# Softmax attention with a linear-memory branch, then a mixture of experts

A Trainium2 kernel in raw Bass, and a series of changes to it. Each change is traced through the code, then its result is given.

The kernel is hand-synchronised: each engine has its own queue, and every queue but sync's walks `slots()`, the pairs (i, u) with i in `ITERATIONS` and u in 0..15, and semaphores order the queues. For each of the 16 head groups the tensor queue first computes scores for the row maximum in `ps_max`, and two iterations later computes the scores again into the two banks of `ps_score`, which the scalar queue turns into `probs` with Exp. `value_product` multiplies `probs` into `ps_o` once four more Exps are done. Most other work is filed in `TIMETABLE` under a slot, and stages that need a bank of `ps_gen` take turns numbered by `bank_turns`, released through `taken_a` and `taken_v`. The expert features left after the `expert` stages, and the down projections, follow after the slots.

## The inputs

The reference program's inputs, by name, type and shape:

~~~text
L0_attn_hidden_states: float32 [4, 512, 256]
L0_attn_Wq: float32 [256, 256]
L0_attn_Wk: float32 [256, 256]
L0_attn_Wv: float32 [256, 256]
L0_attn_Wo: float32 [256, 256]
L0_attn_gate: float32 [1, 16, 1, 1]
L0_ffn_gate_weight: float32 [8, 256]
L0_ffn_w_gate: float32 [8, 176, 256]
L0_ffn_w_up: float32 [8, 176, 256]
L0_ffn_w_down: float32 [8, 256, 176]
L0_ffn_sw_gate: float32 [352, 256]
L0_ffn_sw_up: float32 [352, 256]
L0_ffn_sw_down: float32 [256, 352]
~~~

## The kernel

This version passes the check below. Parts that the changes do not touch are left out, as marked.

~~~python
from contextlib import ExitStack
import concourse.bass as bass
import numpy as np
from concourse import mybir
F32 = mybir.dt.float32
BF16 = mybir.dt.bfloat16
F16 = mybir.dt.float16
ALU = mybir.AluOpType
ACT = mybir.ActivationFunctionType
AX_X = mybir.AxisListType.X
P = 128
B, S, H = 4, 512, 256
HEADS, D = 16, 16
TILES = S // P
HC = H // P
HG = 4
GB = HEADS // HG
NG = B * GB
UNITS = HG * TILES
SCALE = D ** -0.5
EPS = 1e-5
PASSES = ((0, 0), (0, 1), (1, 0))
E, F, FS = 8, 176, 352
FALL = E * F + FS
NF = -(-FALL // P)
NFR = E * F // P
Q_PARTS = (0, 0, 0, 1, 1, 2)
K_PARTS = (0, 1, 2, 0, 1, 0)
KS = len(Q_PARTS) * D
RING = 6
LAG = 32
VALUE_LAG = 6
PAIRS = RING // 2
STACK_INC = 16 * 2 * len(Q_PARTS)
NFS = NF - NFR
HRING = RING * HG
WSCALE = 256.0
SCORE_RING = 2
MAX_RING = 5 - SCORE_RING
LATE_FOR_SCALAR = ("q0", "q1", "k0", "k1", "v0", "v1", "ct0", "ct1", "kt0", "kt1")
LATE_FOR_VECTOR = ("wo0", "wo1")
WPIECES = 4
ROUNDS = (range(0, B - 1), range(B - 1, B))
FEATURES = [(b, f) for b in range(B) for f in [*range(NFR, NF), *range(NFR)]]
EARLY_AT = [(NG + 2, v) for v in (3, 5, 8, 10, 12, 14)] + [(NG + 3, v) for v in (0, 4, 6, 8, 11, 14)] + [(NG + 4, v) for v in (2, 5, 9)]
EARLY = len(EARLY_AT)
def routed_index(n):
    b, f = FEATURES[n]
    return b * NFR + f
def frows(f):
    return min(P, FALL - f * P)
PROJECT = {
    "q0": (0, 14), "q1": (1, 1), "rotate_q": (1, 1), "k0": (1, 9), "split1_q.0": (1, 9), "split1_q.1": (1, 10), "resid_q": (1, 10),
    "k1": (1, 12), "split2_q.0": (1, 12), "split3_q.0": (1, 12), "split2_q.1": (1, 13), "split3_q.1": (1, 13),
    "rotate_k": (1, 13), "exp_q.0": (1, 14), "exp_q.1": (1, 15), "v0": (2, 0), "relu_q.0": (2, 2), "relu_q.1": (2, 4),
    "split1_k.0": (2, 7), "split1_k.1": (2, 8), "resid_k": (2, 8), "feat_q": (2, 8),
    "split2_k.0": (2, 10), "split3_k.0": (2, 10), "split2_k.1": (2, 11), "split3_k.1": (2, 11),
    "exp_k.0": (2, 12), "exp_k.1": (2, 13), "relu_k.0": (2, 14), "relu_k.1": (2, 15), "feat_k": (3, 0),
    "v1": (3, 4), "kt0": (3, 8), "kt1": (3, 14),
    "memory": (4, 3), "mem0": (4, 5), "mem1": (4, 8), "mem2": (4, 10), "mem3": (4, 12),
}
PROJECT_SECOND = PROJECT | {"q0": (1, 1)}
BEFORE = ("q0", "q1", "rotate_q", "split1_q.0", "split1_q.1", "k0", "resid_q.0", "resid_q.1", "split2_q.0", "split2_q.1",
          "k1", "split3_q.0", "split3_q.1", "rotate_k", "split1_k.0", "split1_k.1", "resid_k.0", "resid_k.1",
          "split2_k.0", "split2_k.1", "split3_k.0", "split3_k.1", "exp_q", "relu_q", "v0", "v1")
PROJECT_FIRST = {"feat_q": (4, 0), "exp_k": (4, 0), "relu_k": (4, 0), "feat_k": (4, 3), "kt0": (4, 5), "kt1": (4, 6),
                 "memory": (4, 11), "mem0": (4, 13), "mem1": (4, 14), "mem2": (4, 15), "mem3": (5, 1)}
FINISH = {"ct0": (0, 8), "ct1": (0, 10), "wo0": (0, 13), "wo1": (1, 0), "ln_sqrt": (1, 3), "ln_apply": (1, 5),
          "xt0": (1, 9), "x_high0": (1, 11), "xt1": (1, 12), "x_high1": (1, 14), "logits": (2, 0)}
FINISH_LAST = FINISH
MAXT = (1, 2)
GROUP = {"o_out": (1, 4), "ot": (1, 6)}
WEIGHTS = {("w_high", 0): ((13, 3), (13, 7), (13, 11), (13, 15)), ("w_low", 0): ((14, 1), (14, 5), (14, 9), (14, 13)),
           ("w_high", 1): ((15, 5), (15, 8), (15, 11), (15, 14)), ("w_low", 1): ((16, 0), (16, 1), (16, 3), (16, 7)),
           ("w_high", 2): ((20, 4), (20, 6), (20, 8), (20, 10)), ("w_low", 2): ((20, 5), (20, 7), (20, 9), (20, 11))}
ROUTING = {("centre", 0): (16, 8), ("expert_exp", 0): (16, 10), ("weigh", 0): (16, 12),
           ("cwt", 0): (17, 8), ("cwt", 1): (17, 10), ("cwt", 2): (17, 12),
           ("centre", 1): (20, 0), ("expert_exp", 1): (20, 0), ("weigh", 1): (20, 3), ("cwt", 3): (20, 12)}
def timetable():
    table = {(-1, 0): [(name, 0) for name in BEFORE]}
    def put(iteration, unit, *stage):
        table.setdefault((iteration + unit // UNITS, unit % UNITS), []).append(stage)
    for b in range(B):
        for name, (i, u) in (PROJECT_FIRST, PROJECT_SECOND, PROJECT, PROJECT)[b].items():
            put(max(4 * (b - 1) - (b == 1), -4) + i, u, name, b)
        for name, (i, u) in (FINISH, FINISH, FINISH, FINISH_LAST)[b].items():
            put(4 * b + 4 + i, LAG + u, name, b)
    for (name, w), places in WEIGHTS.items():
        for p, (i, u) in enumerate(places):
            put(i, u, name, (w, p))
    for (name, r), (i, u) in ROUTING.items():
        put(i, u, name, r)
    for G in range(NG):
        put(G + MAXT[0], MAXT[1], "maxt", G)
        for name, (i, u) in GROUP.items():
            put(G + i, LAG + u, name, G)
    for n, (i, u) in enumerate(EARLY_AT):
        put(i, u, "expert", n)
    return table
def stages(i, u):
    return TIMETABLE.get((i, u), [])
ROPED = ("q0", "q1", "k0", "k1")
TO_SCALAR = ("v0", "v1", "kt0", "kt1", "ct0", "ct1")
TO_VECTOR = ("memory", "mem0", "mem1", "mem2", "mem3",
             "wo0", "wo1", "xt0", "xt1", "logits", "maxt", "ot", "cwt")
BANKED = ROPED + TO_SCALAR + TO_VECTOR
ITERATIONS = range(-1, NG + 5)
def to_scalar(s):
    return s[0] in TO_SCALAR or s[0] in ROPED and s[1] > 0
TIMETABLE = timetable()
def bank_turns():
    turn = {}
    for i in ITERATIONS:
        for u in range(UNITS):
            for s in stages(i, u):
                if s[0] in BANKED:
                    turn[s] = len(turn)
    return turn
def build_block(nc, x, xT, wqT, wkT, wvT, woT, gate, cos, sin, blockmask, ident, gwT, rank, select,
                wgT, wuT, wdT, out):
    TURN = bank_turns()
    TURNS = sorted(TURN, key=TURN.get)
    def nth(s):
        return sum(to_scalar(x) == to_scalar(s) for x in TURNS[:TURN[s] + 1])
    with ExitStack() as ctx:
        def sb(name, shape, dt=F32):
            return ctx.enter_context(nc.sbuf_tensor(name, shape, dt))
        def sem(name):
            return ctx.enter_context(nc.semaphore(name))
        banks = [ctx.enter_context(nc.psum_tensor(f"bank{n}", [P, 512], F32)) for n in range(8)]
        ps_score = banks[0:SCORE_RING]
        ps_max = banks[SCORE_RING:5]
        ps_o = banks[5]
        ps_gen = banks[6:8]
        ps_gate, ps_up, ps_cw, ps_y = banks[0:2], banks[2:4], banks[4:6], banks[6:8]
        xT_sb = sb("xT_sb", [P, B, HC, S])
        xpair = [xT_sb[:, b, :, :].rearrange("p c t -> p (c t)").bitcast(F16).rearrange("p (j c t) -> p j c t", j=2, c=HC)
                 for b in range(B)]
        xt32 = sb("xt32", [P, HC, S])
        x_sb = sb("x_sb", [P, B * TILES, H])
        wq_sb, wk_sb, wv_sb, wo_sb = (sb(n, [P, HC, H]) for n in ("wq_sb", "wk_sb", "wv_sb", "wo_sb"))
        cs_sb = sb("cs_sb", [P, 2, S])
        mask_sb = sb("mask_sb", [P, 8, D + 1])
        ident_sb = sb("ident_sb", [P, P])
        gmix = sb("gmix", [P, 4, HEADS])
        eps_sb = sb("eps_sb", [P, 1])
        work = sb("work", [P, 7168])
        prod = work[:, 0:2048].rearrange("p (k t) -> p k t", k=4)
        rot = [work[:, 2048 + 1024 * t:3072 + 1024 * t].rearrange("p (c t) -> p c t", c=HC) for t in range(2)]
        part = [[work[:, 4096 + 512 * (3 * t + j):4608 + 512 * (3 * t + j)].bitcast(BF16)
                 .rearrange("p (c t) -> p c t", c=HC) for j in range(3)] for t in range(2)]
        wpair = [work[:, 2 * FALL * w:2 * FALL * (w + 1)].bitcast(F16).rearrange("p (j n) -> p j n", j=2)
                 for w in range(2)]
        wg_sb, wu_sb = (w.rearrange("p j (c f) -> p j c f", c=HC) for w in wpair)
        linear = sb("linear", [P, 4 * HC * S])
        resid, exp_r, feat_k = (linear[:, 1024 * n:1024 * (n + 1)].rearrange("p (c t) -> p c t", c=HC) for n in range(3))
        kf_tok = linear[:, 3072:4096].rearrange("p (t f) -> p t f", t=TILES)
        w_raw = linear
        feat = [sb("feat_q", [P, HC, S])[:, :, :], feat_k]
        cwT = feat[0][0:3 * E, :, :].rearrange("p c t -> p (c t)").bitcast(BF16)
        mem_bd = sb("mem_bd", [P, 2, HC, 8 * (D + 1)])
        mem_tok = sb("mem_tok", [P, 2, TILES, H])
        rden = sb("rden", [P, 2, HC, 8])
        stack = sb("stack", [P, 2 * RING * HG * S], BF16)
        qk = stack[:, :].rearrange("p (w r h t) -> p w r h t", r=RING, w=2, h=HG)
        hid = stack[:, :].bitcast(F16).rearrange("p (n j t) -> p n j t", j=2, t=S)
        v_sb = sb("v_sb", [P, 2, TILES, HEADS, 2 * D])
        probs_w = sb("probs_w", [P, 8 * S])
        probs = probs_w[:, :].rearrange("p (n t) -> p n t", n=8)
        wpair.append(probs_w[:, 0:NF * H].bitcast(F16).rearrange("p (j n) -> p j n", j=2))
        wd_sb = wpair[2].rearrange("p j (f n) -> p j f n", f=NF)
        mx = sb("mx", [P, 2, UNITS])
        mneg = sb("mneg", [UNITS, 2, P])
        mres = sb("mres", [UNITS, P])
        mpart = [sb(f"mpart{j}", [UNITS, 2, P], BF16) for j in range(3)]
        o_sb = sb("o_sb", [P, 2, S])
        rsum = sb("rsum", [P, 2, TILES, HG])
        c_tok = sb("c_tok", [P, TILES, H])
        ct_sb = sb("ct_sb", [P, HC, S])
        stats = sb("stats", [P, TILES, 6])
        mv = sb("mv", [P, TILES, 2])
        std = sb("std", [P, 2, TILES])
        NT = B * TILES
# ... lines 184 to 219 left out
        def w_blocks(w):
            n = 2 * FALL if w < 2 else (NF - 1) * H
            edges = [n * p // WPIECES for p in range(WPIECES + 1)]
            blocks = [[(P, slice(lo, hi))] for lo, hi in zip(edges, edges[1:])]
            if w == 2:
                blocks[-1].append((frows(NF - 1), slice((NF - 1) * H, NF * H)))
            return blocks
        def split_step(of, b):
            w = int(of[0] == "k")
            cs = slice(int(of[2]), int(of[2]) + 1) if "." in of else slice(0, HC)
            return w, cs, HC * (2 * b + w) + cs.stop
        def rotate(eng, nc_eng, b, w):
            if b == 0:
                after_turn(eng, ("k1" if w else "q1", b))
            else:
                eng.wait_ge(rope_ready, 2 * b + w - 1)
            nc_eng.tensor_tensor(rot[w][:, 0, :], prod[:, 0, :], prod[:, 3, :], ALU.subtract)
            nc_eng.tensor_tensor(rot[w][:, 1, :], prod[:, 1, :], prod[:, 2, :], ALU.add).then_inc(rotated, 1)
        def feature(eng, nc_eng, b, w):
            eng.wait_ge(elu_parts, HC * (2 * b + w + 1))
            nc_eng.scalar_tensor_tensor(out=feat[w], in0=exp_r, scalar=1.0, in1=feat[w], op0=ALU.min, op1=ALU.add)\
                .then_inc(feat_ready, 1)
        def first_rest(eng, nc_eng, of, b):
            w, cs, done = split_step(of, b)
            eng.wait_ge(split1, done)
            if 2 * b + w > 0:
                eng.wait_ge(split3, done - HC)
            nc_eng.tensor_tensor(resid[:, cs, :], rot[w][:, cs, :], part[w][0][:, cs, :], ALU.subtract)\
                .then_inc(resid_ready, cs.stop - cs.start)
        def third_part(eng, nc_eng, of, b):
            w, cs, done = split_step(of, b)
            eng.wait_ge(split2, done)
            nc_eng.tensor_tensor(part[w][2][:, cs, :], resid[:, cs, :], part[w][1][:, cs, :], ALU.subtract)\
                .then_inc(split3, cs.stop - cs.start)
        def to_read(i, u, late):
            n = i * UNITS + u - 1
            before = stages(n // UNITS, n % UNITS) if n >= 0 else []
            return [s for s in before if s[0] in late] + [s for s in stages(i, u) if i < 0 or s[0] not in late]
        def slots():
            for i in ITERATIONS:
                for u in range(UNITS):
                    yield i, u
        def after_stack(eng, G):
            pair = G // 2
            eng.wait_ge(stacked[pair % PAIRS], STACK_INC * (pair // PAIRS + 1))
        def after_turn(eng, s):
            eng.wait_ge(taken_a if to_scalar(s) else taken_v, nth(s))
        block = ctx.enter_context(nc.Block())
        @block.sync
        def _(sp):
            def load_xT(b):
                sp.dma_start(xT_sb[:, b, :, :], xT[:, b * S:(b + 1) * S].rearrange("(c p) t -> p c t", p=P)).then_inc(ld_x[b], 16)
# ... lines 272 to 281 left out
            def stack_pair(pair):
                b, c = pair // HC, pair % HC
                if pair >= PAIRS:
                    sp.wait_ge(score_ready, 2 * UNITS * (pair - PAIRS + 1))
                r = 2 * (pair % PAIRS)
                for w, parts in ((0, Q_PARTS), (1, K_PARTS)):
                    for n, j in sorted(enumerate(parts), key=lambda x: x[1]):
                        sp.wait_ge((split1, split2, split3)[j], HC * (2 * b + w) + c + 1)
                        sp.dma_start(qk[n * D:(n + 1) * D, w, r:r + 2, :, :], part[w][j][:, c, :])\
                            .then_inc(stacked[pair % PAIRS], 16)
# ... lines 292 to 300 left out
            for i in range(1, NG + 1):
                G = i - 1
                sp.wait_ge(mneg_split, G + 1)
                for j in range(3):
                    sp.dma_start(qk[KS + j:KS + j + 1, 0, G % RING, :, :], mpart[j][:, G % 2, :])\
                        .then_inc(maxed[G % 2], 16)
                if i % 2 == 0 and GB <= i + 2 < NG:
                    stack_pair((i + 2) // 2)
                if i == NG - 4:
                    sp.wait_ge(ready, TURN[("memory", B - 1)] + 1)
                    sp.wait_ge(split3, HC * 2 * B)
                    sp.wait_ge(feat_ready, 2 * B)
                    sp.dma_start(w_raw[:, 0:2 * FALL].rearrange("p (c f) -> p c f", c=HC),
                                 wgT.rearrange("(c p) f -> p c f", p=P)).then_inc(ld_w[0], 16)
                if i == NG - 2:
                    sp.wait_ge(w_low, WPIECES)
                    sp.dma_start(w_raw[:, 0:2 * FALL].rearrange("p (c f) -> p c f", c=HC),
# ... lines 318 to 331 left out
        def _(pe):
            def open_turn(s):
                n = TURN[s]
                if n >= 2:
                    after_turn(pe, TURNS[n - 2])
                return ps_gen[n % 2]
            def project(dst, w, b, c):
                for k in range(HC):
                    ins = nc.tensor.matmul(dst[:, 0:S], w[:, k, c * P:(c + 1) * P],
                                           xT_sb[:, b, k, :], start=(k == 0), stop=(k == HC - 1))
                return ins
            def banked(s):
# ... lines 344 to 387 left out
                elif kind == "maxt":
                    pe.wait_ge(max_taken, UNITS * (b + 1))
                    ins = nc.tensor.transpose(g[0:UNITS, 0:P], mx[:, b % 2, :], ident_sb[:])
                elif kind == "ot":
                    pe.wait_ge(o_taken, b + 1)
# ... lines 393 to 401 left out
                    after_turn(pe, (f"ct{n}", b))
                    if b == 0 and n == 0:
                        pe.wait_ge(ld_late, 16 * 5)
                    for t in range(2):
                        for c in range(HC):
                            ins = nc.tensor.matmul(g[:, t * H:(t + 1) * H], ct_sb[:, c, (2 * n + t) * P:(2 * n + t + 1) * P],
                                                   wo_sb[:, c, :], start=(c == 0), stop=(c == HC - 1))
                elif kind == "xt":
                    pe.wait_ge(normed, b + 1)
                    for c in range(HC):
                        for t in range(2):
                            o = (c * 2 + t) * P
                            ins = nc.tensor.transpose(g[:, o:o + P], x_sb[:, b * TILES + 2 * n + t, c * P:(c + 1) * P],
                                                      ident_sb[:])
                elif kind == "cwt":
                    pe.wait_ge(cw_ready, 1 if b in ROUNDS[0] else 2)
                    for t in range(TILES):
                        ins = nc.tensor.transpose(g[0:3 * E, t * P:(t + 1) * P], cw3[:, b * TILES + t, :], ident_sb[:])
                elif kind == "logits":
                    after_turn(pe, ("xt1", b))
                    for t in range(TILES):
                        for c in range(HC):
                            ins = nc.tensor.matmul(g[:, t * E:(t + 1) * E], xt32[:, c, t * P:(t + 1) * P], gw_sb[:, c, :],
                                                   start=(c == 0), stop=(c == HC - 1))
                ins.then_inc(ready, 1)
            def feature_chunk(n):
                b, f = FEATURES[n]
                R = frows(f)
                if n == 0:
                    pe.wait_ge(w_low, 2 * WPIECES)
                if f == NFR:
                    pe.wait_ge(x_low, 2 * b + 2)
                if n >= 2:
                    pe.wait_ge(silu_done, n - 1)
                for dst, w, s in ((ps_gate[n % 2], wg_sb, gate_ready), (ps_up[n % 2], wu_sb, up_ready)):
                    if s is up_ready and n >= 2:
                        pe.wait_ge(up_taken, n - 1)
                    for c in range(HC):
                        for p, (jw, jx) in enumerate(PASSES):
                            ins = nc.tensor.matmul(dst[0:R, :], w[:, jw, c, f * P:f * P + R], xpair[b][:, jx, c, :],
                                                   start=(c == 0 and p == 0), stop=(c == HC - 1 and p == 2))
                    ins.then_inc(s, 1)
                if f < NFR:
                    m = routed_index(n)
                    if f == 0:
                        after_turn(pe, ("cwt", b))
                    if m == 1:
                        pe.wait_ge(o_taken, NG)
                    if m >= 2:
                        pe.wait_ge(hid_ready, m - 1)
                    nc.tensor.matmul(ps_cw[m % 2][:, :], sel_sb[:, f * P:(f + 1) * P], cwT[:, b * S:(b + 1) * S],
                                     start=True, stop=True).then_inc(cwb_ready, 1)
            def value_product(m):
                G, t = m // TILES, m % TILES
                b = G // GB
                pe.wait_ge(exp_done, HG * (m + 1))
                if t == 0:
                    if G % GB == 0:
                        after_turn(pe, ("v1", b))
                    if G >= 1:
                        pe.wait_ge(o_taken, G)
                for h in range(HG):
                    ins = nc.tensor.matmul(ps_o[32 * h:32 * h + 32, :], v_sb[:, b % 2, t, (G % GB) * HG + h, :],
                                           probs[:, (HG * m + h) % 8, :], start=(t == 0), stop=(t == TILES - 1))
                ins.then_inc(pv_done, 1)
            for i, u in slots():
                t, h = u // HG, u % HG
                if 0 <= i < NG:
                    if u == 0:
                        after_stack(pe, i)
                    n = UNITS * i + u
                    if n >= MAX_RING:
                        pe.wait_ge(max_taken, n - MAX_RING + 1)
                    nc.tensor.matmul(ps_max[n % MAX_RING][:, :], qk[0:KS, 0, i % RING, h, t * P:(t + 1) * P],
                                     qk[0:KS, 1, i % RING, h, :], start=True, stop=True).then_inc(max_ready, 1)
                n = UNITS * i + u - LAG
                j = n // UNITS
                t, h = n % UNITS // HG, n % HG
                if 0 <= j < NG:
                    if n % UNITS == 0:
                        pe.wait_ge(maxed[j % 2], 48 * (j // 2 + 1))
                        if j == 0:
                            pe.wait_ge(ones_ready, 1)
                    if n >= SCORE_RING:
                        pe.wait_ge(exp_done, n - SCORE_RING + 1)
                    nc.tensor.matmul(ps_score[n % SCORE_RING][:, :], qk[0:KS + 3, 1, j % RING, h, t * P:(t + 1) * P],
                                     qk[0:KS + 3, 0, j % RING, h, :], start=True, stop=True).then_inc(score_ready, 1)
                m = (n - VALUE_LAG) // HG
                if (n - VALUE_LAG) % HG == 0 and 0 <= m < NG * TILES:
                    value_product(m)
                for s in stages(i, u):
                    if s[0] in BANKED:
                        banked(s)
                    if s[0] == "expert":
                        feature_chunk(s[1])
            def down(b):
                if b == 0:
                    pe.wait_ge(w_low, 3 * WPIECES)
                pe.wait_ge(hid_low, NF * (b + 1))
                for t in range(TILES):
                    if b == B - 1:
                        dst = banks[(6, 7, 4, 5)[t]][:, 0:H]
                        if t < 2:
                            pe.wait_ge(y_taken, TILES * b - 2 + 2 * t)
                    else:
                        dst = ps_y[t // 2][:, (t % 2) * H:(t % 2 + 1) * H]
                        if t == 0:
                            if b == 0:
                                after_turn(pe, TURNS[-1])
                            else:
                                pe.wait_ge(y_taken, TILES * b)
                    for n in range(NF * b, NF * (b + 1)):
                        f = FEATURES[n][1]
                        R = frows(f)
                        for p, (jh, jw) in enumerate(PASSES):
                            ins = nc.tensor.matmul(dst, hid[0:R, n % HRING, jh, t * P:(t + 1) * P], wd_sb[0:R, jw, f, :],
                                                   start=(n == NF * b and p == 0), stop=(n == NF * (b + 1) - 1 and p == 2))
                    ins.then_inc(y_ready, 1)
            for n in range(EARLY, len(FEATURES)):
                feature_chunk(n)
                if n >= NF and n % NF == 1:
                    down(n // NF - 1)
            down(B - 1)
        @block.scalar
        def _(act):
            def banked(s):
                name, b = s
                g = ps_gen[TURN[s] % 2]
                kind, n = name.rstrip("0123"), int(name[-1])
                act.wait_ge(ready, TURN[s] + 1)
                if kind in ("q", "k"):
                    w = int(kind == "k")
                    if n == 0:
                        act.wait_ge(resid_ready, HC * (2 * b + w - 1))
                    dst, src = rot[w][:, n, :], g[:, :]
                if kind == "v":
                    if b == 0 and n == 0:
                        act.wait_ge(init_p, 1)
                    if b >= 2:
                        act.wait_ge(pv_done, GB * TILES * (b - 1))
                    dst, src = v_sb[:, b % 2, 2 * n:2 * n + 2, :, 0:D], g[:, :].rearrange("p (t h d) -> p t h d", t=2, h=HEADS)
                if kind == "kt":
                    dst, src = kf_tok[:, 2 * n:2 * n + 2, :], g[:, :].rearrange("p (t f) -> p t f", t=2)
                if kind == "ct":
                    dst, src = ct_sb[:, :, 2 * n * P:(2 * n + 2) * P], g[:, :].rearrange("p (c t) -> p c t", c=HC)
                nc.scalar.activation(dst, src, ACT.Copy).then_inc(taken_a, 1)
            def feature_chunk(n):
                R = frows(FEATURES[n][1])
                act.wait_ge(gate_ready, n + 1)
                if n >= 2:
                    act.wait_ge(up_taken, n - 1)
                elif n == 0:
                    act.wait_ge(pv_done, NG * TILES)
                nc.scalar.activation(gact[n % 2][0:R, :], ps_gate[n % 2][0:R, :], ACT.Silu, scale=1.0 / WSCALE)\
                    .then_inc(silu_done, 1)
                if n >= 1:
                    high_part(n - 1)
            def high_part(n):
                b, f = FEATURES[n]
                R = frows(f)
                if n == 0:
                    act.wait_ge(score_ready, NG * UNITS)
                if f >= NFR:
                    act.wait_ge(up_taken, n + 1)
                else:
                    act.wait_ge(hid_ready, routed_index(n) + 1)
                if n >= HRING:
                    act.wait_ge(y_ready, TILES * ((n - HRING) // NF + 1))
                nc.scalar.activation(hid[0:R, n % HRING, 0, :], hfull[n % 2][0:R, :], ACT.Copy).then_inc(hid_high, 1)
            for i, u in slots():
                n = UNITS * i + u - LAG
                if 0 <= n < NG * UNITS:
                    act.wait_ge(score_ready, n + 1)
                    if n >= 8:
                        act.wait_ge(pv_done, n // HG - 1)
                    nc.scalar.activation(probs[:, n % 8, :], ps_score[n % SCORE_RING][:, :], ACT.Exp, scale=SCALE)\
                        .then_inc(exp_done, 1)
                for s in to_read(i, u, LATE_FOR_SCALAR):
                    name, b = s
                    if name in BANKED and to_scalar(s):
                        banked(s)
                    if name == "mem0" and b == 0:
                        act.wait_ge(ld_small, 32)
                        nc.scalar.activation(gmix[:, 1, :], gmix[:, 0, :], ACT.Exp, scale=-1.0).then_inc(sigm, 1)
                    if name == "o_out":
                        act.wait_ge(pv_done, TILES * (b + 1))
                        if b >= 2:
                            act.wait_ge(ready, TURN[("ot", b - 2)] + 1)
                        nc.scalar.activation(o_sb[:, b % 2, :], ps_o[:, :], ACT.Copy).then_inc(o_taken, 1)
                    if name == "ln_sqrt":
                        after_turn(act, ("wo1", b))
                        act.wait_ge(init_v, 1)
                        nc.scalar.activation(std[:, 0, :], mv[:, :, 1], ACT.Sqrt, bias=eps_sb[:, 0:1])\
                            .then_inc(std_ready, 1)
                    if name in ("x_high0", "x_high1"):
                        n = int(name[-1])
                        after_turn(act, (f"xt{n}", b))
                        tokens = slice(2 * n * P, 2 * (n + 1) * P)
                        nc.scalar.activation(xpair[b][:, 0, :, tokens], xt32[:, :, tokens], ACT.Copy).then_inc(x_high, 1)
                    if name == "w_high":
                        w, p = b
                        if p == 0:
                            act.wait_ge(ld_w[w], 16 if w < 2 else 32)
                        if w == 0 and p == 0:
                            for G in range(NG - GB, NG):
                                after_stack(act, G)
                        if w == 2 and p == 0:
                            act.wait_ge(pv_done, NG * TILES)
                        for rows, cols in w_blocks(w)[p]:
                            ins = nc.scalar.activation(wpair[w][0:rows, 0, cols], w_raw[0:rows, cols], ACT.Copy, scale=WSCALE)
                        ins.then_inc(w_high, 1)
                    if name == "expert_exp":
                        act.wait_ge(centred, b + 1)
                        n0, n1 = ROUNDS[b][0] * TILES, (ROUNDS[b][-1] + 1) * TILES
                        nc.scalar.activation(rt[:, 1, n0:n1, :], rt[:, 0, n0:n1, :], ACT.Exp).then_inc(exped, 1)
                    if name == "expert":
                        feature_chunk(b)
                    kind, _, of = name.partition("_")
                    if kind in ("split1", "split2", "exp", "relu"):
                        w, cs, done = split_step(of, b)
                        k = 2 * b + w
                        if kind == "split1":
                            act.wait_ge(rotated, k + 1)
                            if b > 0:
                                for c in range(HC):
                                    after_stack(act, GB * (b - 1) + 2 * c)
                            nc.scalar.activation(part[w][0][:, cs, :], rot[w][:, cs, :], ACT.Copy).then_inc(split1, cs.stop - cs.start)
                        if kind == "split2":
                            act.wait_ge(resid_ready, done)
                            nc.scalar.activation(part[w][1][:, cs, :], resid[:, cs, :], ACT.Copy).then_inc(split2, cs.stop - cs.start)
                        if kind == "exp":
                            act.wait_ge(rotated, k + 1)
                            if k > 0:
                                act.wait_ge(feat_ready, k)
                            nc.scalar.activation(exp_r[:, cs, :], rot[w][:, cs, :], ACT.Exp)
                        if kind == "relu":
                            if b > 0:
                                act.wait_ge(ready, TURN[("kt1" if w else "mem3", b - 1)] + 1)
                            nc.scalar.activation(feat[w][:, cs, :], rot[w][:, cs, :], ACT.Relu).then_inc(elu_parts, cs.stop - cs.start)
            for n in range(EARLY, len(FEATURES)):
                feature_chunk(n)
                if n >= NF and n % NF == 6:
                    act.wait_ge(stats_ready, n // NF)
                    nc.scalar.activation(std[:, 0, :], mv[:, :, 1], ACT.Sqrt, bias=eps_sb[:, 0:1]).then_inc(std_ready, 1)
            high_part(len(FEATURES) - 1)
            for t in range(TILES):
                act.wait_ge(stats_ready, B + t)
                nc.scalar.activation(std[:, 0, t:t + 1], mv[:, t, 1:2], ACT.Sqrt, bias=eps_sb[:, 0:1]).then_inc(std_ready, 1)
        @block.gpsimd
        def _(pool):
# ... lines 652 to 654 left out
            def link(ins):
                chain[0] += 1
                ins.then_inc(pch, 1)
                pool.wait_ge(pch, chain[0])
            def rest(n):
                R = frows(FEATURES[n][1])
                pool.wait_ge(hid_high, n + 1)
                nc.gpsimd.tensor_tensor(hid[0:R, n % HRING, 1, :], hfull[n % 2][0:R, :], hid[0:R, n % HRING, 0, :],
                                        ALU.subtract).then_inc(hid_low, 1)
            for i, u in slots():
                for name, b in stages(i, u):
# ... lines 666 to 681 left out
                    if name == "maxt":
                        G = b
# ... lines 684 to 700 left out
        def _(dve):
            chain = [0]
            def link(ins):
                chain[0] += 1
                ins.then_inc(vch, 1)
                dve.wait_ge(vch, chain[0])
            ones2 = float(np.frombuffer(np.array([0x3F80, 0x3F80], np.uint16).tobytes(), np.float32)[0])
            ones_rows = stack[KS:KS + 3, RING * HG * S:].bitcast(F32)
            nc.vector.memset(ones_rows, ones2).then_inc(ones_ready, 1)
            link(nc.vector.memset(eps_sb[:], EPS))
            nc.vector.memset(std[:], 1.0).then_inc(init_v, 1)
            def banked(s):
# ... lines 713 to 738 left out
                elif kind == "maxt":
                    if b >= 2:
                        dve.wait_ge(mneg_split, b - 1)
                    ins = nc.vector.tensor_scalar(mneg[:, b % 2, :], g[0:UNITS, 0:P], -1.0, None, ALU.mult)
                elif kind == "ot":
                    G, bb = b, b // GB
                    gv = g[:, :].rearrange("p (t h d) -> p t h d", t=TILES, h=HG)
                    h0 = (G % GB) * HG
                    link(nc.vector.reciprocal(rsum[:, 0, :, :], gv[:, :, :, D]))
                    link(nc.vector.tensor_tensor(rsum[:, 1, :, :], rsum[:, 0, :, :],
                                                 gmix[:, 3, h0:h0 + HG].unsqueeze(1).broadcast_to([P, TILES, HG]), ALU.mult))
                    if G % GB == 0 and bb > 0:
                        dve.wait_ge(ready, TURN[("ct1", bb - 1)] + 1)
                    for t in range(TILES):
                        ins = nc.vector.tensor_tensor(
                            c_tok[:, t, h0 * D:(h0 + HG) * D].rearrange("p (h d) -> p h d", h=HG),
                            gv[:, t, :, 0:D], rsum[:, 1, t, :].unsqueeze(2).broadcast_to([P, HG, D]), ALU.mult)
                    link(ins)
                    cv = c_tok[:, :, h0 * D:(h0 + HG) * D]
                    ins = nc.vector.tensor_tensor(cv, cv, mem_tok[:, bb % 2, :, h0 * D:(h0 + HG) * D], ALU.add)
                elif kind == "wo":
                    n0 = b * TILES + 2 * n
# ... lines 761 to 779 left out
            def normalise(b, k):
                dve.wait_ge(std_ready, k + 1)
                link(nc.vector.reciprocal(std[:, 1, :], std[:, 0, :]))
                for t in range(TILES):
                    row = x_sb[:, b * TILES + t, :]
                    ins = nc.vector.tensor_scalar(row, row, mv[:, t, 0:1], std[:, 1, t:t + 1], ALU.subtract, ALU.mult)
                ins.then_inc(normed, 1)
            def feature_chunk(n):
                b, f = FEATURES[n]
                R = frows(f)
# ... lines 790 to 803 left out
            def across(a):
                return a.unsqueeze(2).broadcast_to([P, a.shape[1], E])
            def tiles_of(r):
                return slice(ROUNDS[r][0] * TILES, (ROUNDS[r][-1] + 1) * TILES)
            def centre(r):
                N = tiles_of(r)
                dve.wait_ge(taken_v, nth(("logits", ROUNDS[r][-1])))
                link(nc.vector.tensor_reduce(rs[:, 0, N], lg_sb[:, N, :], AX_X, ALU.max))
                nc.vector.tensor_tensor(rt[:, 0, N, :], lg_sb[:, N, :], across(rs[:, 0, N]), ALU.subtract).then_inc(centred, 1)
            def weigh(r):
                N = tiles_of(r)
# ... lines 815 to 845 left out
            for i, u in slots():
                if 0 <= i < NG:
                    n = UNITS * i + u
                    t, h = u // HG, u % HG
                    dve.wait_ge(max_ready, n + 1)
                    if u == 0 and i >= 2:
# ... lines 852 to 892 left out
            def finish_tile(b, t):
                n = b * TILES + t
                dve.wait_ge(y_ready, n + 1)
                y = banks[(6, 7, 4, 5)[t]][:, 0:H] if b == B - 1 else ps_y[t // 2][:, (t % 2) * H:(t % 2 + 1) * H]
                nc.vector.scalar_tensor_tensor(out=x_sb[:, n, :], in0=y, scalar=1.0 / WSCALE, in1=x_sb[:, n, :],
                                               op0=ALU.mult, op1=ALU.add).then_inc(y_taken, 1)
                dve.wait_ge(y_taken, n + 1)
                link(nc.vector.bn_stats(stats[:, t, :], x_sb[:, n, :]))
                ins = nc.vector.bn_aggr(mv[:, t, :], stats[:, t, :])
                if t == TILES - 1 or b == B - 1:
                    ins.then_inc(stats_ready, 1)
# ... lines 904 to 919 left out
def kernel(**inputs):
# ... lines 921 to 923 left out
    def arr(name):
        return np.asarray(inputs["L0_" + name])
# ... lines 926 to 932 left out
    select = (np.tile(feature_expert[None, :] == np.arange(E)[:, None], (3, 1)) / WSCALE).astype(ml_dtypes.bfloat16)
    xs = arr("attn_hidden_states").reshape(B * S, H)
    def stackT(routed, shared):
        return np.concatenate([routed.reshape(E * F, H), shared], axis=0)
    arrays = {
# ... lines 938 to 944 left out
        "rank": np.tile(np.arange(E, 0, -1, dtype=np.float32), (P, 1)),
# ... lines 946 to 952 left out
    for name in list(arrays):
        a = np.ascontiguousarray(arrays[name])
        arrays[name] = a
        aps[name] = nc.dram_tensor(name, a.shape, mybir.dt.from_np(a.dtype), kind="ExternalInput").ap()
    out = nc.dram_tensor("out", (B * S, H), F32, kind="ExternalOutput").ap()
# ... lines 958 to 961 left out
~~~

## The check

Each version is built for the chip and then run in the instruction-level simulator with its race detector on. The run must end, and the outputs must be finite and agree with the reference within bounds. A version can fail by a data race (a PSUM bank conflict among them), a semaphore race, a deadlock, NaN or inf, wrong values, a read of memory that it has not written, or a refusal by the build. The simulator fills memory that was never written with NaN and refuses most reads of bytes that still belong to an earlier tile.

## Change 1, to the kernel above

~~~diff
--- before.py
+++ after.py
@@ -28,8 +28,7 @@
 K_PARTS = (0, 1, 2, 0, 1, 0)
 KS = len(Q_PARTS) * D
 RING = 6
-LAG = 32
-VALUE_LAG = 6
+LAG = 2
 PAIRS = RING // 2
 STACK_INC = 16 * 2 * len(Q_PARTS)
 NFS = NF - NFR
@@ -84,7 +83,7 @@
         for name, (i, u) in (PROJECT_FIRST, PROJECT_SECOND, PROJECT, PROJECT)[b].items():
             put(max(4 * (b - 1) - (b == 1), -4) + i, u, name, b)
         for name, (i, u) in (FINISH, FINISH, FINISH, FINISH_LAST)[b].items():
-            put(4 * b + 4 + i, LAG + u, name, b)
+            put(4 * b + 6 + i, u, name, b)
     for (name, w), places in WEIGHTS.items():
         for p, (i, u) in enumerate(places):
             put(i, u, name, (w, p))
@@ -93,7 +92,7 @@
     for G in range(NG):
         put(G + MAXT[0], MAXT[1], "maxt", G)
         for name, (i, u) in GROUP.items():
-            put(G + i, LAG + u, name, G)
+            put(G + LAG + i, u, name, G)
     for n, (i, u) in enumerate(EARLY_AT):
         put(i, u, "expert", n)
     return table
@@ -104,7 +103,7 @@
 TO_VECTOR = ("memory", "mem0", "mem1", "mem2", "mem3",
              "wo0", "wo1", "xt0", "xt1", "logits", "maxt", "ot", "cwt")
 BANKED = ROPED + TO_SCALAR + TO_VECTOR
-ITERATIONS = range(-1, NG + 5)
+ITERATIONS = range(-1, NG + LAG + 3)
 def to_scalar(s):
     return s[0] in TO_SCALAR or s[0] in ROPED and s[1] > 0
 TIMETABLE = timetable()
@@ -474,20 +473,19 @@
                         pe.wait_ge(max_taken, n - MAX_RING + 1)
                     nc.tensor.matmul(ps_max[n % MAX_RING][:, :], qk[0:KS, 0, i % RING, h, t * P:(t + 1) * P],
                                      qk[0:KS, 1, i % RING, h, :], start=True, stop=True).then_inc(max_ready, 1)
-                n = UNITS * i + u - LAG
-                j = n // UNITS
-                t, h = n % UNITS // HG, n % HG
+                j = i - LAG
                 if 0 <= j < NG:
-                    if n % UNITS == 0:
+                    if u == 0:
                         pe.wait_ge(maxed[j % 2], 48 * (j // 2 + 1))
                         if j == 0:
                             pe.wait_ge(ones_ready, 1)
+                    n = UNITS * j + u
                     if n >= SCORE_RING:
                         pe.wait_ge(exp_done, n - SCORE_RING + 1)
                     nc.tensor.matmul(ps_score[n % SCORE_RING][:, :], qk[0:KS + 3, 1, j % RING, h, t * P:(t + 1) * P],
                                      qk[0:KS + 3, 0, j % RING, h, :], start=True, stop=True).then_inc(score_ready, 1)
-                m = (n - VALUE_LAG) // HG
-                if (n - VALUE_LAG) % HG == 0 and 0 <= m < NG * TILES:
+                m = (UNITS * j + u - 6) // HG
+                if (UNITS * j + u - 6) % HG == 0 and 0 <= m < NG * TILES:
                     value_product(m)
                 for s in stages(i, u):
                     if s[0] in BANKED:
~~~

The change restates LAG as two iterations, not 32 units, rewrites the tensor queue's score and value indexing and the timetable offsets to match, and leaves the scalar queue's Exp loop as printed. Two things are to be checked: whether the scalar loop's `n = UNITS * i + u - LAG` keeps its `score_ready` waits satisfiable in queue order, and whether `value_product` gets every m in its former slot.

With `LAG = 2` the scalar loop's `n = UNITS * i + u - LAG` is 16i + u - 2, so n = 0 falls in slot (0, 2). There `act.wait_ge(score_ready, n + 1)` stands ahead of the stages that `to_read` returns. Those are `q0` and `q1` of b = 1, filed at (0, 1) and read one slot late. `v0` and `v1` of b = 0 have brought `taken_a` to 2, so the `q0` copy makes the third increment.

On the tensor queue `j = i - LAG` reaches 0 only at slot (2, 0), where the first `score_ready` increment stands. Ahead of it comes `kt0` of b = 0 at (0, 5), turn 8. `open_turn` holds it for turn 6, which is `q0` of b = 1, so it needs `taken_a` at 3. The scalar queue waits for a score matmul behind `kt0`, and `kt0` waits for a copy behind the Exp: a deadlock.

The index of `value_product`, 16(i - 2) + u - 6, equals the former 16i + u - 32 - 6. Every m keeps its slot, but the first, (2, 6), is never reached.

Verdict: it deadlocks.

Result: the version deadlocked.

~~~text
DeadlockException: Deadlock detected!
simulate(): machine quiescent with 12 timeline(s) still parked — deadlock:
  Core 0: ACT waits for PE, PE waits for ACT.
  Core 0: ACT is stuck at I-3955 (Activation, kernel.py:575): score_ready (Sem123) is 0 and must be >= 1. PE I-513 (Matmult, kernel.py:485) would add 1, but comes 71 instructions after I-399, where PE is stuck; 255 more instructions would add to it.
  Core 0: PE is stuck at I-399 (EventSemaphore, just before kernel.py:372): taken_a (Sem118) is 2 and must be >= 3. ACT I-3958 (Activation, kernel.py:545) would add 1, but comes 2 instructions after I-3955, where ACT is stuck; 33 more instructions would add to it.
[cut]
~~~

## Change 2, to the kernel above

This one passes the check and is taken as given; a later change starts from it.

~~~diff
--- before.py
+++ after.py
@@ -486,8 +486,8 @@
                         pe.wait_ge(exp_done, n - SCORE_RING + 1)
                     nc.tensor.matmul(ps_score[n % SCORE_RING][:, :], qk[0:KS + 3, 1, j % RING, h, t * P:(t + 1) * P],
                                      qk[0:KS + 3, 0, j % RING, h, :], start=True, stop=True).then_inc(score_ready, 1)
-                m = (n - VALUE_LAG) // HG
-                if (n - VALUE_LAG) % HG == 0 and 0 <= m < NG * TILES:
+                m = (UNITS * j + u - 6) // HG
+                if (UNITS * j + u - 6) % HG == 0 and 0 <= m < NG * TILES:
                     value_product(m)
                 for s in stages(i, u):
                     if s[0] in BANKED:
~~~

## Change 3, on top of change 2

~~~diff
--- before.py
+++ after.py
@@ -28,8 +28,7 @@
 K_PARTS = (0, 1, 2, 0, 1, 0)
 KS = len(Q_PARTS) * D
 RING = 6
-LAG = 32
-VALUE_LAG = 6
+LAG = 2
 PAIRS = RING // 2
 STACK_INC = 16 * 2 * len(Q_PARTS)
 NFS = NF - NFR
@@ -84,7 +83,7 @@
         for name, (i, u) in (PROJECT_FIRST, PROJECT_SECOND, PROJECT, PROJECT)[b].items():
             put(max(4 * (b - 1) - (b == 1), -4) + i, u, name, b)
         for name, (i, u) in (FINISH, FINISH, FINISH, FINISH_LAST)[b].items():
-            put(4 * b + 4 + i, LAG + u, name, b)
+            put(4 * b + 6 + i, u, name, b)
     for (name, w), places in WEIGHTS.items():
         for p, (i, u) in enumerate(places):
             put(i, u, name, (w, p))
@@ -93,7 +92,7 @@
     for G in range(NG):
         put(G + MAXT[0], MAXT[1], "maxt", G)
         for name, (i, u) in GROUP.items():
-            put(G + i, LAG + u, name, G)
+            put(G + LAG + i, u, name, G)
     for n, (i, u) in enumerate(EARLY_AT):
         put(i, u, "expert", n)
     return table
@@ -104,7 +103,7 @@
 TO_VECTOR = ("memory", "mem0", "mem1", "mem2", "mem3",
              "wo0", "wo1", "xt0", "xt1", "logits", "maxt", "ot", "cwt")
 BANKED = ROPED + TO_SCALAR + TO_VECTOR
-ITERATIONS = range(-1, NG + 5)
+ITERATIONS = range(-1, NG + LAG + 3)
 def to_scalar(s):
     return s[0] in TO_SCALAR or s[0] in ROPED and s[1] > 0
 TIMETABLE = timetable()
@@ -474,14 +473,13 @@
                         pe.wait_ge(max_taken, n - MAX_RING + 1)
                     nc.tensor.matmul(ps_max[n % MAX_RING][:, :], qk[0:KS, 0, i % RING, h, t * P:(t + 1) * P],
                                      qk[0:KS, 1, i % RING, h, :], start=True, stop=True).then_inc(max_ready, 1)
-                n = UNITS * i + u - LAG
-                j = n // UNITS
-                t, h = n % UNITS // HG, n % HG
+                j = i - LAG
                 if 0 <= j < NG:
-                    if n % UNITS == 0:
+                    if u == 0:
                         pe.wait_ge(maxed[j % 2], 48 * (j // 2 + 1))
                         if j == 0:
                             pe.wait_ge(ones_ready, 1)
+                    n = UNITS * j + u
                     if n >= SCORE_RING:
                         pe.wait_ge(exp_done, n - SCORE_RING + 1)
                     nc.tensor.matmul(ps_score[n % SCORE_RING][:, :], qk[0:KS + 3, 1, j % RING, h, t * P:(t + 1) * P],
@@ -569,8 +567,9 @@
                     act.wait_ge(y_ready, TILES * ((n - HRING) // NF + 1))
                 nc.scalar.activation(hid[0:R, n % HRING, 0, :], hfull[n % 2][0:R, :], ACT.Copy).then_inc(hid_high, 1)
             for i, u in slots():
-                n = UNITS * i + u - LAG
-                if 0 <= n < NG * UNITS:
+                j = i - LAG
+                if 0 <= j < NG:
+                    n = UNITS * j + u
                     act.wait_ge(score_ready, n + 1)
                     if n >= 8:
                         act.wait_ge(pv_done, n // HG - 1)
~~~

The change counts LAG in iterations, two of them, and rewrites the tensor and scalar loops, the timetable offsets and ITERATIONS to use it so. Two things are to be checked: whether the score matmul's t, h and n, now taken from u and j, match the former values in every slot, and whether the scalar queue's Exp keeps its place relative to the stages and to `score_ready`.

At the top of the tensor loop stands `t, h = u // HG, u % HG`, ahead of both guards, so it also runs at i = 16 and 17. The deleted line took t and h from n = 16(i - 2) + u, whose remainders modulo 16 and 4 are u and u % 4: the same values. Inside `if 0 <= j < NG:` the line `n = UNITS * j + u` replaces the max block's 16i + u, so n runs from 0 at (2, 0) to 255 at (17, 15). `if u == 0` matches n % 16 == 0, and the index of `value_product` uses only j and u.

In the scalar loop `0 <= j < NG` selects i = 2..17, exactly where 16i + u - 32 lies in 0..255. Exp n shares its slot with score n, and both precede the stages. Score n needs n - 1 Exps and Exp n needs n + 1 scores, so the chain always runs backwards through the two banks.

`GROUP` lands at G + 2 + i, `FINISH` at 4b + 6 + i and the range ends at 21, each the value that 32 units gave.

Verdict: it passes the check.

Result: the version passed the check.

## Change 4, on top of change 3

~~~diff
--- before.py
+++ after.py
@@ -479,7 +479,6 @@
                         pe.wait_ge(maxed[j % 2], 48 * (j // 2 + 1))
                         if j == 0:
                             pe.wait_ge(ones_ready, 1)
-                    n = UNITS * j + u
                     if n >= SCORE_RING:
                         pe.wait_ge(exp_done, n - SCORE_RING + 1)
                     nc.tensor.matmul(ps_score[n % SCORE_RING][:, :], qk[0:KS + 3, 1, j % RING, h, t * P:(t + 1) * P],
~~~

The change deletes `n = UNITS * j + u` ahead of the score matmul in the tensor queue. Two things are to be checked: whether the n that reaches `pe.wait_ge(exp_done, n - SCORE_RING + 1)` counts score units, so that the scalar queue can meet the wait, and whether `ps_score[n % SCORE_RING]` names the bank that the Exp for the same unit reads, also once i reaches NG.

In the tensor loop the only other assignment to n is `n = UNITS * i + u` in the max block. At slot (2, 0), where j first reaches 0, n is therefore 32 and not 0. That is not below SCORE_RING, so the queue takes `pe.wait_ge(exp_done, n - SCORE_RING + 1)`, which asks for 31 Exps before the first score matmul. The scalar loop does keep n = 16j + u: in the same slot its first Exp waits for `score_ready` at 1. Only the score matmul raises `score_ready`, and it stands behind the wait on `exp_done`; only that Exp and its successors raise `exp_done`, which is still 0. Each queue waits for the other, and the kernel deadlocks.

For i below 16 the bank would be right, because 16i and 16j differ by 32, an even number. From i = 16 the max block is skipped and n stays at 255, so all 32 remaining units would name bank 1 and ask for 254 Exps when at most 224 scores exist. This second fault lies fourteen iterations behind the first, so slot (2, 0) stops the queue before it.

Verdict: it deadlocks.

Result: the version deadlocked.

~~~text
DeadlockException: Deadlock detected!
simulate(): machine quiescent with 40 timeline(s) still parked — deadlock:
  core 0 I-122: parked on SemWait { wait: SyncWait { sync_type: semaphore, id: 138, ant_name: Some("mneg_split"), wait_mode: sem_ge_imm, wait_value: Some(2), wait_reg: None }, receive_overhead_ns: 0 }
  core 0 I-4019: parked on SemWait { wait: SyncWait { sync_type: semaphore, id: 123, ant_name: Some("score_ready"), wait_mode: sem_ge_imm, wait_value: Some(1), wait_reg: None }, receive_overhead_ns: 8 }
  core 0 I-4021: parked on DeviceAcquire { device: Engine { engine: Activation, component: WAIT_STAGE }, role: OTHER, parts: DeviceParts { mask: 65535, mode: 0 } }
  core 0 I-4023: parked on DeviceAcquire { device: Engine { engine: Activation, component: WAIT_STAGE }, role: OTHER, parts: DeviceParts { mask: 65535, mode: 0 } }
[cut]
~~~
